# A change to a kernel

A Trainium2 kernel in raw Bass for eight cores. Each change is traced through the code before it is run; then its result is given, and at the end why.

## The inputs

From the reference program:

~~~python
kernel_name = 'mk_seq_postln_d1_jaxref_1024_1f0ce2'
~~~

The reference program's inputs, by name, type and shape, before any split over the cores:

~~~text
L0_attn_x: float32 [4, 4096, 1024]
L0_attn_W_in: float32 [1024, 1024]
L0_attn_b_in: float32 [1024]
L0_attn_B_mat: float32 [1024, 16]
L0_attn_C_mat: float32 [16, 1024]
L0_attn_W_B: float32 [1024, 1024]
L0_attn_b_B: float32 [1024]
L0_attn_W_D: float32 [1024, 1024]
L0_attn_b_D: float32 [1024]
L0_attn_W_out: float32 [1024, 1024]
L0_attn_b_out: float32 [1024]
L0_attn_W_ig: float32 [1024, 16]
L0_attn_b_ig: float32 [16]
L0_attn_W_fg: float32 [1024, 16]
L0_attn_b_fg: float32 [16]
L0_attn_gamma: float32 [1024]
L0_attn_beta: float32 [1024]
L0_ffn_w1: float32 [4096, 1024]
L0_ffn_conv_w: float32 [4096, 1, 3]
L0_ffn_conv_b: float32 [4096]
L0_ffn_w2: float32 [1024, 4096]
~~~

## The kernel

This version passes the check below. Parts that the changes do not touch are left out, as marked.

~~~python
import contextlib
import numpy as np
import ml_dtypes
import concourse.bass as bass
import concourse.mybir as mybir
from concourse.bass_utils import run_bass_kernel_spmd
F32 = mybir.dt.float32
BF16 = mybir.dt.bfloat16
I16 = mybir.dt.int16
F8 = mybir.dt.float8e4
AF = mybir.ActivationFunctionType
OP = mybir.AluOpType
AX = mybir.AxisListType.X
B, T, H, S, DH = 4, 4096, 1024, 16, 4096
EXT = T // 2 + 4
EXTP = 2176
EPS = 1e-5
NT = (EXT + 127) // 128
GM = 80
AW = 256
AWM = EXT - 7 * AW
NAG = 8
SW = 4 * AWM
RS = 5
NU = 32
NPRE = 8
GW = 256
NG = (T // 2) // GW
HW = GW + 2
NP = 16
RING = 48
MXP = 4
DQP = 10
QUANT_AT = {5: 0, 6: 1, 8: 2, 9: 3, 11: 4, 12: 5, 14: 6, 15: 7}
NSTEP = NP * (NG + 2) + 3
RQW = 384
def agroup(g):
    g0 = g * AW
    g1 = EXT if g == NAG - 1 else g0 + AW
    return g0, g1 - g0
def tile_group(t):
    g = min(t // 2, NAG - 1)
    return g, t - 2 * g
def tile_rows(t):
    return min(EXT, (t + 1) * 128) - t * 128
def group_tiles(g):
    return range(2 * g, 2 * g + 2) if g < NAG - 1 else range(2 * g, NT)
def tern_at(slot):
    k = slot - 16
    if 0 <= k < 2 * NU:
        return "t1", 1 + k // NU, k % NU
    p, m = divmod(slot - T2_SLOT, 8)
    k = 6 * p + m - 1
    if p >= 0 and 1 <= m <= 6 and k < 2 * NU:
        return "t2", 1 + k // NU, k % NU
    return None
T2_SLOT = 24 + 2 * NU
FIN_SLOT = 16 + 2 * NU
def build_stream():
    s = [("xo", 0, 0), ("xo", 0, 1)]
    s += [("w", 0, c) for c in range(8)]
    s += [("bt", 0, c) for c in range(8)] + [("it", 0, c) for c in range(8)]
    s += [("xq", i, h) for i in range(NPRE) for h in range(2)]
    s += [("w", 1, c) for c in range(8)]
    for slot in range(8, 24 * NAG):
        g, r = divmod(slot, 24)
        if r in (10, 12) and g + 1 < NAG:
            s.append(("xo", g + 1, (r - 10) // 2))
        if slot < 16:
            s.append(("w", 2, slot - 8))
        if tern_at(slot):
            s.append(tern_at(slot))
    return s
STREAM = build_stream()
PLACE = {item: i for i, item in enumerate(STREAM)}
def unit_block(w, i):
    return ((i // 4) * 128, (i % 4) * 1024) if w == 1 else (i * 128, 0)
TILE_SLOTS = {0: 0, 9: 1}
def tile_piece(slot, off):
    g, r = divmod(slot, 24)
    if g < NAG:
        for first, si in TILE_SLOTS.items():
            if r - off == first and g >= 1:
                return 2 * (g - 1) + si
        return None
    v = slot - 24 * NAG - off
    return 2 * (NAG - 1) + v // 9 if v >= 0 and v % 9 == 0 and v // 9 < 3 else None
NSLOT = 24 * NAG
LADDER_STEPS = 30
def build_nc():
    nc = bass.Bass("TRN2", target_bir_lowering=False)
    def din(name, shape, dt=F32):
        return nc.dram_tensor(name, shape, dt, kind="ExternalInput").ap()
    x_tm = din("x_tm", [EXT, H])
    xo_fm = din("xo_fm", [NAG * 2 * 128, SW])
    xq_fm = din("xq_fm", [NPRE * 2 * 128, SW])
    W_in = din("W_in", [H, H])
    W_D = din("W_D", [H, H])
    W_out = din("W_out", [H, H])
    W_in_T = din("W_in_T", [H, H])
    W_B_T = din("W_B_T", [H, H])
    B_cols = din("B_cols", [128, 8 * S])
    ig_cols = din("ig_cols", [128, 8 * S])
    fg_cols = din("fg_cols", [128, 8 * S])
    C_ext = din("C_ext", [81, H])
    b_in_cols = din("b_in_cols", [128, 8])
    b_B_cols = din("b_B_cols", [128, 8])
    b_out_cols = din("b_out_cols", [128, 8])
    b_gate = din("b_gate", [GM, 1])
    gamma_b = din("gamma_b", [128, H])
    beta_b = din("beta_b", [128, H])
    convw = din("convw", [128, 3 * 32])
    convb = din("convb", [128, 32])
    w1t_f = din("w1t_f", [H, DH])
    w2t_f = din("w2t_f", [DH, H])
    qmask = din("qmask", [128, NT])
    hsel = din("hsel", [GM, 1])
    id_f32 = din("id_f32", [128, 128])
    hs_init = din("hs_init", [81, AWM], BF16)
    out_tm = nc.dram_tensor("out_tm", [T // 2, H], F32, kind="ExternalOutput").ap()
    w1q_hbm = nc.dram_tensor("w1q_hbm", [H, DH], F8, kind="Internal").ap()
    w2q_hbm = nc.dram_tensor("w2q_hbm", [DH, H], F8, kind="Internal").ap()
    r1_hbm = nc.dram_tensor("r1_hbm", [EXT, H], F32, kind="Internal").ap()
    r1q_hbm = nc.dram_tensor("r1q_hbm", [EXTP, H], BF16, kind="Internal").ap()
    root = contextlib.ExitStack()
    st_b = contextlib.ExitStack()
    st_c = contextlib.ExitStack()
    def psum(stack, name, shape):
        return stack.enter_context(nc.psum_tensor(name, shape, F32))
    def sem(name):
        return root.enter_context(nc.semaphore(name))
    SIZES = {"small": 3616, "win": 32768, "wdx": 32768 + 16640, "wout": 32768,
# ... lines 133 to 138 left out
    def at(reg, name, shape, dt=F32):
        size = 4 if dt == F32 else 1 if dt == F8 else 2
        for n in shape[1:]:
            size *= n
        t = nc.alloc_sbuf_tensor_at(name, shape, dt, offset=fill[reg])
        fill[reg] += (size + 31) // 32 * 32
        assert fill[reg] <= start[reg] + SIZES[reg], (name, reg)
        return t
    s_idf = at("small", "s_idf", [128, 128])
    s_mean = at("small", "s_mean", [128, 2])
    dqcols = at("small", "dqcols", [128, NT])
    s_convw = at("small", "s_convw", [128, 3 * 32])
    s_convb = at("small", "s_convb", [128, 32])
# ... lines 152 to 154 left out
    tcl = [at("small", f"tcl{i}", [128, 12]) for i in range(2)]
    s_qmask = at("small", "s_qmask", [128, NT])
    s_qm127 = at("small", "s_qm127", [128, NT])
    s_hsel = at("small", "s_hsel", [GM, 1])
    s_ones = at("small", "s_ones", [128, 128])
# ... lines 160 to 183 left out
    CA = at("mid", "CA", [81, H], BF16)
# ... lines 185 to 259 left out
    tr_pe = sem("tr_pe")
    lad_v = sem("lad_v")
    lad_a = sem("lad_a")
    lad_g = sem("lad_g")
# ... lines 264 to 298 left out
    NEARLY, NMID, NLATE = 4, 12, 2
    LV, LA, LG = 11, 3, 12
    OC = 7
    def wait_loaded(eng, *item):
        i = PLACE[item]
        eng.wait_ge(st_ld[i % RS], 16 * (i // RS + 1))
    def wait_used(eng, *item):
        i = PLACE[item]
        eng.wait_ge(st_free[i % RS], i // RS + 1)
    def buf(*item):
        return stream[PLACE[item] % RS]
    def freed(*item):
        return st_free[PLACE[item] % RS]
    def wait_slot(eng, n):
        if n < 4:
            return
        g, r = divmod(n - 4, 24)
        ph, m = divmod(r, 8)
        eng.wait_ge((xp_ev, y_ev, z_ev)[ph], g * 8 + m + 1)
    def wait_stream_done(eng):
        for item in STREAM[-RS:]:
            wait_used(eng, *item)
    def wait_attention(eng, ph):
        eng.wait_ge(attn_mm, 24 * (NAG - 1) + 8 * (ph + 1))
    def wait_ladder(eng):
        eng.wait_ge(lad_v, LV * NT)
        eng.wait_ge(lad_a, LA * NT)
        eng.wait_ge(lad_g, LG * NT)
        eng.wait_ge(r1_st, 16 * NT)
        eng.wait_ge(r1q_st, 16 * (NT + 1))
    def x_index(kind, g, h):
        if kind == "xq":
            return 2 + 2 * g + h
        return h if g == 0 else 16 + 2 * g + h
    def gate_item(kind, g):
        if kind == "xq":
            return 1 + g, (1 + g) % 2, 1 + g % 2
        return (0, 0, 0) if g == 0 else (NPRE + g, 0, g % 2)
    def scan_index(kind, g):
        return g if kind == "xq" else NPRE + g
    def sp_tern_store(sp, w, i):
        k = (w - 1) * NU + i
        r0, c0 = unit_block(w, i)
        sp.wait_ge(t2_cast, k + 1)
        sp.dma_start(out=(w1q_hbm, w2q_hbm)[w - 1][r0:r0 + 128, c0:c0 + 1024],
                     in_=tb[k % 4][:]).then_inc(tb_st[k % 4], 16)
    def sp_consts_mid(sp):
        for dst, src in ((s_idf, id_f32), (s_hsel, hsel), (s_qmask, qmask), (bbc, b_B_cols),
                         (bgate, b_gate), (s_boutc, b_out_cols), (hsA[0], hs_init),
                         (hsA[1], hs_init), (s_convw, convw), (s_convb, convb)):
            sp.dma_start(out=dst[:], in_=src[:]).then_inc(c_mid, 16)
        sp.dma_start(out=xtm[0:81, :], in_=C_ext[:]).then_inc(c_mid, 16)
        sp.dma_start(out=CA[0:1, 0:AWM], in_=hs_init[1:2, :]).then_inc(c_mid, 16)
    def sp_consts_late(sp):
        sp.dma_start(out=s_gamb[:], in_=gamma_b[:]).then_inc(c_late, 16)
        sp.dma_start(out=s_betb[:], in_=beta_b[:]).then_inc(c_late, 16)
# ... lines 355 to 378 left out
    def sp_group_r1q(sp, g):
        a0 = g * GW
        if g >= 2:
            sp.wait_ge(m1_mm, NP * (g - 1))
        sp.wait_ge(r1q_st, 16 * (2 * g + 4))
        for c in range(8):
            sp.dma_start(out=r1qg[g % 2][:, c * RQW:(c + 1) * RQW],
                         in_=r1q_hbm[a0:a0 + RQW, c * 128:(c + 1) * 128],
                         transpose=True).then_inc(r1t_ld[g % 2], 16)
    def sp_stage_c(sp):
# ... lines 389 to 402 left out
        for qd in range(4):
            d = w2q[:, qd * 8 * H:(qd + 1) * 8 * H].rearrange("p (c t) -> p c t", c=8)
            sp.dma_start(out=d, in_=w2q_hbm[qd * 1024:(qd + 1) * 1024, :].rearrange(
                "(c p) t -> p c t", p=128)).then_inc(w2_ld, 16)
        for L in range(1, NG + 2):
            g2 = L - 2
            if g2 == 0:
                wait_ladder(sp)
            for tn in (2 * g2, 2 * g2 + 1) if g2 >= 0 else ():
                if tn >= 2:
                    sp.wait_ge(out_st[tn % 2], 16 * (tn // 2))
                sp.dma_start(out=o_t[tn % 2][:], in_=r1_hbm[tn * 128 + 2:tn * 128 + 130, :]
                             ).then_inc(r1g_ld[tn % 2], 16)
            if L + 1 < NG:
                sp_group_r1q(sp, L + 1)
            for tn in (2 * g2, 2 * g2 + 1) if g2 >= 0 else ():
                sp.wait_ge(o_nrm, tn + 1)
                sp.dma_start(out=out_tm[tn * 128:(tn + 1) * 128, :], in_=o_t[tn % 2][:]
                             ).then_inc(out_st[tn % 2], 16)
        for i in range(2):
            sp.wait_ge(out_st[i], 16 * NG)
    def pe_fold_b(pe, c):
        wait_loaded(pe, "bt", 0, c)
        for nh in range(2):
            mm = pe.matmul(ps_tr[0:S, nh * 512:(nh + 1) * 512], bmt[:, c * S:(c + 1) * S],
                           buf("bt", 0, c)[:, nh * 512:(nh + 1) * 512],
                           start=(c == 0), stop=(c == 7))
        mm.then_inc(freed("bt", 0, c), 1)
# ... lines 431 to 485 left out
    def pe_transposes(pe, t):
        g, si = tile_group(t)
        uw = tile_rows(t)
        pe.wait_ge(z_ev, 8 * (g + 1))
        if t >= 1:
            pe.wait_ge(lad_v, LV * (t - 1) + 4)
        for m in range(8):
            c0 = m * AWM + si * 128
            tr = pe.transpose(ps_tr[0:uw, m * 128:(m + 1) * 128],
                              zS[g % 2][:, c0:c0 + uw], s_idf[:])
        tr.then_inc(tr_pe, 1)
    def pe_chunk(pe, slot):
        g, r = divmod(slot, 24)
        ph, m = divmod(r, 8)
        g0, w = agroup(g)
        od = ps_a[:, (slot % 4) * 512:(slot % 4) * 512 + w]
# ... lines 502 to 504 left out
            wc = k * H + m * 128
            if m == 0:
                if g == 0:
                    wait_used(pe, "w", ph, k)
                if ph == 0 and k % 4 == 0:
                    pe.wait_ge(x_hi, x_index("xo", g, k // 4) + 1)
                    wait_used(pe, "xo", g, k // 4)
                elif ph > 0:
                    pe.wait_ge((xp_lo, y_lo)[ph - 1], g * 8 + k + 1)
            mh = src_h[:, k * AWM:k * AWM + w]
            ml = src_l[:, k * AWM:k * AWM + w]
            pe.matmul(od, W_hi[ph][:, wc:wc + 128], mh, start=(k == 0), stop=False)
            pe.matmul(od, W_hi[ph][:, wc:wc + 128], ml, start=False, stop=False)
            mm = pe.matmul(od, W_lo[ph][:, wc:wc + 128], mh,
                           start=False, stop=(k == 7 and ph != 1))
        if ph == 1:
            if m == 0:
                pe.wait_ge(hs_lo, g + 1)
                pe.wait_ge(ca_hi, 4)
            mm = pe.matmul(od, CA[:, m * 128:(m + 1) * 128], hsA[g % 2][:, 0:w],
                           start=False, stop=True)
        mm.then_inc(attn_mm, 1)
    def pe_stage_b(pe):
        pe_chunk(pe, 0)
        pe.wait_ge(c_early, 16 * NEARLY)
        for c in range(8):
            pe_fold_b(pe, c)
            if c in (1, 3, 5):
                pe_chunk(pe, (c + 1) // 2)
        pe.nop().then_inc(gt_mm, 1)
        pe_chunk(pe, 4)
        pe.wait_ge(c_mid, 16 * NMID)
        pe_fold_rest(pe)
        pe_gates(pe, "xo", 0)
        for i in range(NPRE):
            pe_gates(pe, "xq", i)
        for slot in range(8, NSLOT):
            pe_chunk(pe, slot)
            if tile_piece(slot, 0) is not None:
                pe_transposes(pe, tile_piece(slot, 0))
            g, r = divmod(slot, 24)
            if r == 20 and g + 1 < NAG:
                pe_gates(pe, "xo", g + 1)
            if slot == FIN_SLOT:
                pe.wait_ge(fin_v, 1)
                pe.matmul(ps_g[1][:, 0:2], s_ones[:], tsum[:], start=True, stop=True
                          ).then_inc(fin_mm, 1)
    def pe_m2(pe, g, j):
        si, r = divmod(j, 64)
        nh, c = divmod(r, 32)
        tn = 2 * g + si
        if j < 32 and c % 4 == 0:
            pe.wait_ge(q_cast, 8 * g + c // 4 + 1)
            if g == 0:
                pe.wait_ge(w2_ld, 16 * 4)
        if c == 0 and tn >= 1:
            pe.wait_ge(o_ev, 2 * (tn - 1) + nh + 1)
        mm = pe.matmul(ps_o[:, nh * 512:(nh + 1) * 512],
                       hq_b[g % 2][:, c * GW + si * 128:c * GW + si * 128 + 128],
                       w2q[:, c * H + nh * 512:c * H + nh * 512 + 512],
                       start=(c == 0), stop=(c == 31))
        if c == 31:
            mm.then_inc(m2_mm, 1)
    def pe_m1(pe, L, p):
        n = NP * L + p
        if n >= 2:
            pe.wait_ge(h_ev, n - 1)
        if p == 0:
            pe.wait_ge(r1t_ld[L % 2], 128 * (L // 2 + 1))
        if L == 0 and p % 4 == 0:
            pe.wait_ge(w1_ld[p // 4], 16)
        for i in range(2):
            m = 2 * p + i
            for c in range(8):
                mm = pe.matmul(ps_m1[n % 2][:, i * 512:i * 512 + HW],
                               w1q[:, c * DH + m * 128:c * DH + m * 128 + 128],
                               r1qg[L % 2][:, c * RQW + 1:c * RQW + 1 + HW],
                               start=(c == 0), stop=(c == 7))
        mm.then_inc(m1_mm, 1)
    def pe_dq(pe, g):
        pe.wait_ge(lad_g, LG * (2 * g + 3))
        if g >= 2:
            pe.wait_ge(mx_v, 3 * (g - 2) + 1)
        for t, c0, c1 in ((2 * g, 1, 128), (2 * g + 1, 0, 128), (2 * g + 2, 0, 3)):
            o = (t - 2 * g) * 128 + c0 - 1
            mm = pe.matmul(ps_t[:, o:o + c1 - c0],
                           dqcols[:, t:t + 1].to_broadcast([128, 128]), s_idf[:, c0:c1],
                           start=True, stop=True)
        mm.then_inc(dq_mm, 1)
    def pe_stage_c(pe):
        pe.wait_ge(z_ev, 8 * NAG)
        pe.wait_ge(gate_sg, 2 * (NPRE + NAG))
        pe.wait_ge(gate_u, NPRE + NAG)
        pe.wait_ge(fin_v, 2)
        pe_dq(pe, 0)
        for i in range(NP * (NG + 2)):
            L, p = divmod(i, NP)
            q, g2 = L - 1, L - 2
            if tile_piece(NSLOT + i, 0) is not None:
                pe_transposes(pe, tile_piece(NSLOT + i, 0))
            if i == 2 * NP:
                pe.wait_ge(lad_v, LV * NT)
            if g2 >= 0:
                for j in range(8 * p, 8 * p + 8):
                    pe_m2(pe, g2, j)
            if p == MXP + 1 and 0 <= q < NG:
                pe.wait_ge(mx_v, 3 * q + 2)
                if q >= 1:
                    pe.wait_ge(q_v, 8 * q)
                for si in range(2):
                    mm = pe.matmul(ps_s[:, si * 128:(si + 1) * 128],
                                   acol[q % 2][:, 4 + si:5 + si].to_broadcast([128, 128]),
                                   s_idf[:], start=True, stop=True)
                mm.then_inc(s2_bc, 1)
            if L < NG:
                pe_m1(pe, L, p)
            if p == DQP and L + 1 < NG:
                pe_dq(pe, L + 1)
            if p == MXP and 0 <= q < NG:
                pe.wait_ge(h_max, (NP + 1) * (q + 1))
                pe.wait_ge(dq_cp, min(L, NG - 1) + 1)
                for si in range(2):
                    tr = pe.transpose(ps_t[:, si * 128:(si + 1) * 128],
                                      rmax[:, si * 128:(si + 1) * 128], s_idf[:])
                tr.then_inc(mx_tr, 1)
    def dve_lo_stream(v, kind, g, h):
        slot = g % 2 if kind == "xo" else (g + 1) % 2
        s_ = slice(h * SW, (h + 1) * SW)
        v.wait_ge(x_hi, x_index(kind, g, h) + 1)
        v.tensor_sub(X_lo[slot][:, s_], buf(kind, g, h)[:], X_hi[slot][:, s_]
                     ).then_inc(freed(kind, g, h), 1)
    def dve_lo_weight(v, wi, c):
        s_ = slice(c * H, (c + 1) * H)
        v.wait_ge(w_hi, wi * 8 + c + 1)
        v.tensor_sub(W_lo[wi][:, s_], buf("w", wi, c)[:, 0:H], W_hi[wi][:, s_]
                     ).then_inc(freed("w", wi, c), 1)
    def dve_u(v, kind, g):
        n, bank, st = gate_item(kind, g)
        w = agroup(g)[1] if kind == "xo" else AW
        u = gs[st][64:80, AWM:AWM + w]
        v.wait_ge(gate_sg, 2 * n + 2)
        if kind == "xq" and g >= 2:
            v.wait_ge(scan_v, scan_index("xq", g - 2) + 1)
        if kind == "xo" and g >= 1:
            v.wait_ge(scan_v, scan_index("xo", g - 1) + 1)
        v.scalar_tensor_tensor(u, ps_g[bank][0:S, 0:w], bG[0:S, :], gs[st][32:48, 0:w],
                               OP.add, OP.mult).then_inc(gate_u, 1)
    def dve_scan(v, kind, g):
        n, bank, st = gate_item(kind, g)
        k = scan_index(kind, g)
        w = agroup(g)[1] if kind == "xo" else AW
        if kind == "xq" and g == 0:
            init = 0.0
        elif kind == "xo" and g == 0:
            init = hs0[:]
        else:
            pst = 1 + (g - 1) % 2 if kind == "xq" else gate_item("xo", g - 1)[2]
            pw = AW
            init = gs[pst][0:S, pw - 1:pw]
            v.wait_ge(scan_v, k)
        v.wait_ge(gate_u, n + 1)
        if kind == "xo" and g >= 2:
            v.wait_ge(hs_lo, g - 1)
        v.tensor_tensor_scan(gs[st][0:S, 0:w], gs[st][64:80, 0:w],
                             gs[st][64:80, AWM:AWM + w], init, OP.mult, OP.add
                             ).then_inc(scan_v, 1)
    def dve_hs_lo(v, g):
        w = agroup(g)[1]
        v.wait_ge(hs_hi, 2 * g + 2)
        v.tensor_sub(hsA[g % 2][32:48, 0:w], gs[g % 2][0:S, 0:w], hsA[g % 2][0:S, 0:w]
                     ).then_inc(hs_lo, 1)
    def dve_start(v):
        v.memset(s_ones[:], 1.0).then_inc(setup_v, 1)
        v.memset(dqcols[:], 0.0).then_inc(setup_v, 1)
        v.memset(s_mhalf[:], -0.5).then_inc(setup_v, 1)
        v.memset(ab[:, 0:8 * GM], 0.0).then_inc(setup_v, 1)
        v.memset(q_b[:], 0.0).then_inc(pad_v, 1)
        for h in range(2):
            dve_lo_stream(v, "xo", 0, h)
        for c in range(8):
            dve_lo_weight(v, 0, c)
        v.wait_ge(c_mid, 16 * NMID)
        v.tensor_scalar(s_qm127[:], s_qmask[:], 127.0, None, OP.mult).then_inc(setup_v, 1)
        v.wait_ge(setup_v, 5)
        v.wait_ge(c_early, 16 * NEARLY)
        v.wait_ge(ca_hi, 3)
        v.tensor_sub(CA[64:81, :], xtm[64:81, :], t_s[64:81, :].bitcast(BF16)[:, 0:H]
                     ).then_inc(ca_hi, 1)
        Gv = ab[:, 0:8 * GM].rearrange("p (c t) -> p c t", c=8)
        v.tensor_copy(Gv[:, :, 32:48], wigt[:].rearrange("p (c t) -> p c t", c=8)
                      ).then_inc(g_fill, 1)
        v.tensor_copy(Gv[:, :, 64:80], wfgt[:].rearrange("p (c t) -> p c t", c=8)
                      ).then_inc(g_fill, 1)
        for slot in range(5):
            dve_slot(v, slot)
        v.wait_ge(gt_tr, 1)
        v.tensor_copy(Gv[:, :, 0:16], ps_g[0][:, 0:8 * S].rearrange("p (c t) -> p c t", c=8)
                      ).then_inc(g_fill, 1)
        dve_slot(v, 5)
# ... lines 704 to 738 left out
    def dve_tile(v, slot):
        t = tile_piece(slot, 1)
        if t is not None:
            e, b = tile_rows(t), LV * t
            v.wait_ge(tr_pe, t + 1)
            if t >= 1:
                v.wait_ge(lad_g, LG * t)
            for h in range(2):
                v.bn_stats(bst[0][0:e, h * 6:(h + 1) * 6], ps_tr[0:e, h * 512:(h + 1) * 512]
                           ).then_inc(lad_v, 1)
            v.wait_ge(lad_v, b + 2)
            v.bn_aggr(mv[0][0:e, :], bst[0][0:e, :].rearrange("p (c s) -> p c s", c=2)
                      ).then_inc(lad_v, 1)
        t = tile_piece(slot, 2)
        if t is not None:
            e, b = tile_rows(t), LV * t
            v.wait_ge(lad_v, b + 3)
            if t >= 1:
                v.wait_ge(lad_a, LA * (t - 1) + 2)
            v.scalar_tensor_tensor(t_s[0:e, :], ps_tr[0:e, :], mv[0][0:e, 0:1],
                                   s_gamb[0:e, :], OP.subtract, OP.mult).then_inc(lad_v, 1)
        t = tile_piece(slot, 3)
        if t is not None:
            e, b = tile_rows(t), LV * t
            v.wait_ge(lad_v, b + 4)
            v.wait_ge(lad_g, LG * t + 3)
            v.scalar_tensor_tensor(t_s[0:e, :], t_s[0:e, :], lc[0:e, 1:2], xtm[0:e, :],
                                   OP.mult, OP.add).then_inc(lad_v, 1)
        t = tile_piece(slot, 4)
        if t is not None:
            e, b = tile_rows(t), LV * t
            v.wait_ge(lad_v, b + 5)
            for h in range(2):
                v.bn_stats(bst[1][0:e, h * 6:(h + 1) * 6], t_s[0:e, h * 512:(h + 1) * 512]
                           ).then_inc(lad_v, 1)
            v.wait_ge(lad_v, b + 7)
            v.bn_aggr(mv[1][0:e, :], bst[1][0:e, :].rearrange("p (c s) -> p c s", c=2)
                      ).then_inc(lad_v, 1)
        t = tile_piece(slot, 7)
        if t is not None:
            e = tile_rows(t)
            v.wait_ge(lad_a, LA * t + 1)
            v.tensor_reduce(lc[0:e, 6:7], ab[0:e, :], AX, OP.max).then_inc(lad_v, 1)
        t = tile_piece(slot, 8)
        if t is not None:
            e = tile_rows(t)
            v.wait_ge(lad_g, LG * t + 9)
            v.reciprocal(lc[0:e, 9:10], lc[0:e, 8:9]).then_inc(lad_v, 1)
        t = tile_piece(slot, 9)
        if t is not None:
# ... lines 789 to 792 left out
            v.tensor_scalar(q_i[0:e, :], t_s[0:e, :], mv[1][0:e, 0:1], lc[0:e, 11:12],
                            OP.subtract, OP.mult).then_inc(lad_v, 1)
    def dve_unit(v, slot):
        u = tern_at(slot - 1)
        if u and u[0] == "t2":
            k = (u[1] - 1) * NU + u[2]
            v.wait_ge(t2_sc, k + 1)
            if k >= 2:
                v.wait_ge(t2_cast, k - 1)
            v.tensor_scalar(tk[k % 2][:], buf(*u)[:, 0:1024], 1.49, -1.49, OP.min, OP.max
                            ).then_inc(freed(*u), 1)
    def dve_beside(v, slot):
        g, r = divmod(slot, 24)
        if r in (11, 13) and g + 1 < NAG:
            dve_lo_stream(v, "xo", g + 1, (r - 11) // 2)
# ... lines 808 to 826 left out
    def dve_slot(v, slot):
        g, r = divmod(slot, 24)
        ph, m = divmod(r, 8)
        g0, w = agroup(g)
        s_ = slice(m * AWM, m * AWM + w)
# ... lines 832 to 859 left out
    def dve_stage_b(v):
        dve_start(v)
        v.wait_ge(c_late, 16 * NLATE)
        for slot in range(8, NSLOT):
            dve_slot(v, slot)
    def dve_conv(v, n):
        p = n % NP
        for i in range(2):
            m = 2 * p + i
            k = 2 * n + i
            h = hpre[n % 2][:, i * HW:(i + 1) * HW]
            sa = sc_a[n % 2][:, i * GW:(i + 1) * GW]
            v.wait_ge(conv_a, k + 1)
            v.scalar_tensor_tensor(sa, h[:, 0:GW], s_cw[:, m:m + 1], sa, OP.mult, OP.add
                                   ).then_inc(conv_c, 1)
        for i in range(2):
            m = 2 * p + i
            k = 2 * n + i
            h = hpre[n % 2][:, i * HW:(i + 1) * HW]
            sa = sc_a[n % 2][:, i * GW:(i + 1) * GW]
            v.wait_ge(conv_c, k + 1)
            v.scalar_tensor_tensor(sa, h[:, 2:2 + GW], s_cw[:, 64 + m:65 + m], sa, OP.mult,
                                   OP.add).then_inc(conv_d, 1)
    def dve_evict(v, L, p):
        n = NP * L + p
        v.wait_ge(m1_mm, n + 1)
        if p == 0:
            v.wait_ge(dq_cp, L + 1)
        if n >= 2:
            v.wait_ge(conv_a, 2 * (n - 1))
            v.wait_ge(conv_d, 2 * (n - 1))
        v.scalar_tensor_tensor(
            hpre[n % 2][:].rearrange("p (c t) -> p c t", c=2),
            ps_m1[n % 2][:].rearrange("p (c t) -> p c t", c=2)[:, :, 0:HW], 1.0,
            dqs[L % 2][:, None, :].to_broadcast([128, 2, HW]),
            OP.mult, OP.mult).then_inc(h_ev, 1)
    def dve_mx(v, q):
        ac = acol[q % 2]
        v.wait_ge(mx_tr, q + 1)
        v.tensor_reduce(ac[:, 0:2], ps_t[:, 0:GW].rearrange("p (c t) -> p c t", c=2),
                        AX, OP.max).then_inc(mx_v, 1)
        v.wait_ge(mx_v, 3 * q + 1)
        v.reciprocal(ac[:, 2:4], ac[:, 0:2]).then_inc(cw_v, 1)
        v.wait_ge(cw_v, 2 + q)
        v.tensor_scalar(ac[:, 4:6], ac[:, 2:4], 127.0, None, OP.mult).then_inc(mx_v, 1)
        v.tensor_scalar(ac[:, 6:8], ac[:, 0:2], s_mean[:, 1:2], 1.0 / 127.0, OP.mult,
                        OP.mult).then_inc(mx_v, 1)
    def dve_quant(v, q, j):
        J = 8 * q + j
        c0 = (J % 12) * 1024
        if j == 0:
            v.wait_ge(s2_bc, q + 1)
        if J >= 2:
            v.wait_ge(q_cast, J - 1)
        v.wait_ge(conv_s, NP * q + 2 * j + 2)
        v.scalar_tensor_tensor(
            hq_i[J % 2][:].rearrange("p (c t) -> p c t", c=4),
            hact[:, c0:c0 + 1024].rearrange("p (c t) -> p c t", c=4), 1.0,
            ps_s[:, None, 0:GW].to_broadcast([128, 4, GW]),
            OP.mult, OP.mult).then_inc(q_v, 1)
    def dve_max(v, L, p):
        n = NP * L + p
        v.wait_ge(h_abs, n + 1)
        c = (NP + 1) * L + p
        if p == 0:
            if L >= 1:
                v.wait_ge(h_max, c)
            v.tensor_scalar(rmax2[:], habs[n % 2][:], 1e-5, None, OP.max
                            ).then_inc(h_max, 1)
        else:
            v.wait_ge(h_max, c)
            v.tensor_tensor(rmax2[:], rmax2[:], habs[n % 2][:], op=OP.max
                            ).then_inc(h_max, 1)
        if p == NP - 1:
            v.wait_ge(h_max, c + 1)
            if L >= 1:
                v.wait_ge(mx_tr, L)
            v.tensor_tensor(rmax[:], rmax2[:, 0:GW], rmax2[:, GW:2 * GW], op=OP.max
                            ).then_inc(h_max, 1)
    def dve_o_half(v, tn, nh):
        g, si = divmod(tn, 2)
        s_ = slice(nh * 512, (nh + 1) * 512)
        v.wait_ge(m2_mm, 2 * tn + nh + 1)
        if nh == 0:
            v.wait_ge(r1g_ld[tn % 2], 16 * (tn // 2 + 1))
            if tn >= 2:
                v.wait_ge(o_nrm, tn - 1)
        v.scalar_tensor_tensor(o_t[tn % 2][:, s_], ps_o[:, s_], acol[g % 2][:, 6 + si:7 + si],
                               o_t[tn % 2][:, s_], OP.mult, OP.add,
                               accum_out=tcl[tn % 2][:, nh:nh + 1]).then_inc(o_ev, 1)
    def dve_stage_c(v):
        wait_stream_done(v)
        wait_attention(v, 2)
        v.wait_ge(t2_cast, 2 * NU)
        for i in range(4):
            v.wait_ge(tb_st[i], 16 * 2 * NU // 4)
        v.tensor_scalar(s_cw[:, 0:96], s_convw[:, 0:96], s_mean[:, 0:1], None, OP.mult
                        ).then_inc(cw_v, 1)
        v.wait_ge(cw_v, 1)
        for i in range(NSTEP):
            L, p = divmod(i, NP)
            q = L - 1
            if p == MXP + 1 and 0 <= q < NG:
                dve_mx(v, q)
            if p in QUANT_AT and 0 <= q < NG:
                dve_quant(v, q, QUANT_AT[p])
            if i < NP * NG:
                dve_evict(v, L, p)
            if 1 <= i <= NP * NG:
                dve_conv(v, i - 1)
            if 2 <= i <= NP * NG + 1:
                dve_max(v, *divmod(i - 2, NP))
            k = (i - 4) // 4 - 2 * NP // 4
            if i % 4 == 0 and 0 <= k < 4 * NG:
                dve_o_half(v, k // 2, k % 2)
            if i < LADDER_STEPS:
                dve_tile(v, NSLOT + i)
    def act_hi_stream(a, kind, g, h):
        slot = g % 2 if kind == "xo" else (g + 1) % 2
        s_ = slice(h * SW, (h + 1) * SW)
        wait_loaded(a, kind, g, h)
        if kind == "xq" and g == 1:
            a.wait_ge(attn_mm, 8)
            a.wait_ge(gate_mm, 1)
        elif kind == "xq" and g >= 2:
            a.wait_ge(gate_mm, gate_item("xq", g - 2)[0] + 1)
        elif kind == "xo" and g == 1:
            a.wait_ge(gate_mm, gate_item("xq", 6)[0] + 1)
        elif kind == "xo" and g >= 2:
            a.wait_ge(attn_mm, 24 * (g - 1))
        a.activation(X_hi[slot][:, s_], buf(kind, g, h)[:], AF.Copy).then_inc(x_hi, 1)
    def act_hi_weight(a, wi, c):
        wait_loaded(a, "w", wi, c)
        a.activation(W_hi[wi][:, c * H:(c + 1) * H], buf("w", wi, c)[:, 0:H], AF.Copy
                     ).then_inc(w_hi, 1)
    def act_gates(a, kind, g):
        n, bank, st = gate_item(kind, g)
        w = agroup(g)[1] if kind == "xo" else AW
        a.wait_ge(gate_mm, n + 1)
        if kind == "xq" and g >= 2:
            a.wait_ge(scan_v, scan_index("xq", g - 2) + 1)
        if kind == "xo" and g >= 1:
            a.wait_ge(scan_v, scan_index("xo", g - 1))
        for r in (slice(32, 48), slice(64, 80)):
            a.activation(gs[st][r, 0:w], ps_g[bank][r, 0:w], AF.Sigmoid, bias=bG[r, :]
                         ).then_inc(gate_sg, 1)
    def act_hs_hi(a, g):
        w = agroup(g)[1]
        a.wait_ge(scan_v, scan_index("xo", g) + 1)
        if g >= 2:
            a.wait_ge(attn_mm, 24 * (g - 2) + 16)
        for r in (0, 64):
            a.activation(hsA[g % 2][r:r + S, 0:w], gs[g % 2][0:S, 0:w], AF.Copy
                         ).then_inc(hs_hi, 1)
    def act_xtm_load(a, t):
        if t >= 1:
            a.wait_ge(lad_v, LV * (t - 1) + 5)
        else:
            a.wait_ge(ca_hi, 4)
        e = tile_rows(t)
        a.dma_start(out=xtm[0:e, :], in_=x_tm[t * 128:t * 128 + e, :]).then_inc(xtm_ld, 16)
    def act_start(a):
        for dst, src in ((s_binc, b_in_cols), (bmt, B_cols), (wigt, ig_cols), (wfgt, fg_cols)):
            a.dma_start(out=dst[:], in_=src[:]).then_inc(c_early, 16)
        act_hi_stream(a, "xo", 0, 0)
        act_hi_stream(a, "xo", 0, 1)
        for c in range(8):
            act_hi_weight(a, 0, c)
        a.wait_ge(c_mid, 16 * NMID)
        a.activation(CA[0:32, :], xtm[0:32, :], AF.Copy).then_inc(ca_hi, 1)
        a.activation(CA[32:64, :], xtm[32:64, :], AF.Copy).then_inc(ca_hi, 1)
        a.activation(t_s[64:81, :].bitcast(BF16)[:, 0:H], xtm[64:81, :], AF.Copy
                     ).then_inc(ca_hi, 1)
        for slot in range(4):
            act_slot(a, slot)
        a.wait_ge(gt_mm, 1)
        wait_used(a, "bt", 0, 7)
        a.wait_ge(ca_hi, 4)
        a.activation(t_s[0:S, :], ps_tr[0:S, :], AF.Copy).then_inc(gt_ev, 1)
        for slot in range(4, 8):
            act_slot(a, slot)
        wait_used(a, "it", 0, 7)
        a.wait_ge(gt_tr, 1)
        a.activation(t_s[0:GM, :], ps_tr[0:GM, :], AF.Copy).then_inc(wgt_ev, 1)
        a.wait_ge(wgt_tr, 1)
        a.activation(WG_hi[:].rearrange("p (c t) -> p c t", c=2),
                     ps_tr[:].rearrange("p (c t) -> p c t", c=2)[:, :, 0:4 * GM], AF.Copy
                     ).then_inc(wg_hi, 1)
        for i in range(NPRE):
            act_hi_stream(a, "xq", i, 0)
            act_hi_stream(a, "xq", i, 1)
            if i == 0:
                act_gates(a, "xo", 0)
            else:
                act_gates(a, "xq", i - 1)
        act_gates(a, "xq", NPRE - 1)
        for c in range(8):
            if c == 4:
                act_hs_hi(a, 0)
            act_hi_weight(a, 1, c)
    def act_tile(a, slot):
        t = tile_piece(slot, 4)
        if t is not None and t + 1 < NT:
            act_xtm_load(a, t + 1)
        t = tile_piece(slot, 6)
        if t is not None:
            e = tile_rows(t)
            a.wait_ge(lad_g, LG * t + 6)
# ... lines 1068 to 1072 left out
        if t is not None:
            e = tile_rows(t)
            a.wait_ge(lad_v, LV * t + 9)
            a.wait_ge(lad_g, LG * t + 7)
            a.activation(ab[0:e, :], t_s[0:e, :], AF.Identity, bias=lc[0:e, 5:6],
# ... lines 1078 to 1082 left out
        if t is not None:
            e = tile_rows(t)
            a.wait_ge(lad_v, LV * t + 11)
            a.wait_ge(r1q_st, 16 * (t + 1))
            a.activation(q_b[0:e, :], q_i[0:e, :], AF.Copy).then_inc(lad_a, 1)
# ... lines 1088 to 1090 left out
    def act_beside(a, slot):
        g, r = divmod(slot, 24)
        if r in (10, 12) and g + 1 < NAG:
            act_hi_stream(a, "xo", g + 1, (r - 10) // 2)
# ... lines 1095 to 1105 left out
            wait_loaded(a, *u)
            d = buf(*u)[:, 0:1024]
            if u[0] == "t1":
                a.activation(d, d, AF.Abs, accum_out=tacc[:, k:k + 1]).then_inc(freed(*u), 1)
            else:
                if k == 0:
                    a.wait_ge(fin_v, 3)
                a.activation(d, d, AF.Identity, scale=trec[:, u[1] - 1:u[1]]
                             ).then_inc(t2_sc, 1)
        act_tile(a, slot)
    def act_slot(a, slot):
        g, r = divmod(slot, 24)
        ph, m = divmod(r, 8)
        g0, w = agroup(g)
        s_ = slice(m * AWM, m * AWM + w)
        c = g * 8 + m
        if ph == 0:
            a.wait_ge(xp_ev, c + 1)
            a.activation(pB_h[:, s_], zS[g % 2][:, s_], AF.Copy).then_inc(xp_hi, 1)
        elif ph == 1:
            od = ps_a[:, (slot % 4) * 512:(slot % 4) * 512 + w]
            a.wait_ge(attn_mm, slot + 1)
            if c >= 2:
                a.wait_ge(y_lo, c - 1)
            a.activation(yf[m % 2][:, 0:w], od, AF.Tanh).then_inc(y_ev, 1)
            a.wait_ge(y_ev, c + 1)
            a.activation(X_hi[g % 2][:, s_], yf[m % 2][:, 0:w], AF.Copy).then_inc(y_hi, 1)
        act_beside(a, slot)
    def act_stage_b(a):
        act_start(a)
        a.wait_ge(pad_v, 1)
        a.dma_start(out=r1q_hbm[EXT:EXTP, :], in_=q_b[0:EXTP - EXT, :]
                    ).then_inc(r1q_st, 16)
        for slot in range(8, NSLOT):
            act_slot(a, slot)
    def act_tap(a, n):
        p = n % NP
        a.wait_ge(h_ev, n + 1)
        if n >= 2:
            a.wait_ge(conv_s, n - 1)
        for i in range(2):
            m = 2 * p + i
            a.activation(sc_a[n % 2][:, i * GW:(i + 1) * GW],
                         hpre[n % 2][:, i * HW + 1:i * HW + 1 + GW], AF.Identity,
                         bias=s_convb[:, m:m + 1], scale=s_cw[:, 32 + m:33 + m]
                         ).then_inc(conv_a, 1)
    def act_silu(a, n):
        c0 = (n % (RING // 2)) * 2 * GW
        a.wait_ge(conv_d, 2 * n + 2)
        if n >= RING // 2:
            a.wait_ge(q_v, (n - RING // 2) // 2 + 1)
            a.wait_ge(h_abs, n - RING // 2 + 1)
        a.activation(hact[:, c0:c0 + 2 * GW], sc_a[n % 2][:], AF.Silu).then_inc(conv_s, 1)
        a.wait_ge(conv_s, n + 1)
        if n >= 2:
            a.wait_ge(h_max, (NP + 1) * ((n - 2) // NP) + (n - 2) % NP + 1)
        a.activation(habs[n % 2][:], hact[:, c0:c0 + 2 * GW], AF.Abs).then_inc(h_abs, 1)
    def act_cast(a, q, j):
        J = 8 * q + j
        a.wait_ge(q_v, J + 1)
        if q >= 2 and j == 0:
            a.wait_ge(m2_mm, 4 * (q - 1))
        a.activation(hq_b[q % 2][:, j * 1024:(j + 1) * 1024], hq_i[J % 2][:], AF.Copy
                     ).then_inc(q_cast, 1)
    def act_o_square(a, tn):
        a.wait_ge(o_ev, 2 * tn + 2)
        if tn >= 1:
            a.wait_ge(o_sq, tn)
        a.activation(sq_t[:], o_t[tn % 2][:], AF.Square, accum_out=tcl[tn % 2][:, 2:3]
                     ).then_inc(o_sq, 1)
    def act_o_norm(a, tn):
        a.wait_ge(o_col, OC * (tn + 1))
        a.activation(o_t[tn % 2][:], o_t[tn % 2][:], AF.Identity, bias=tcl[tn % 2][:, 9:10],
                     scale=tcl[tn % 2][:, 8:9]).then_inc(o_nrm, 1)
    def act_dq(a, g):
        a.wait_ge(dq_mm, g + 1)
        if g >= 2:
            a.wait_ge(h_ev, NP * (g - 1))
        a.activation(dqs[g % 2][:], ps_t[:, 0:HW], AF.Copy).then_inc(dq_cp, 1)
    def act_stage_c(a):
        wait_stream_done(a)
        wait_attention(a, 2)
        a.wait_ge(t2_cast, 2 * NU)
        a.wait_ge(cw_v, 1)
        for i in range(NSTEP):
            L, p = divmod(i, NP)
            q = L - 1
            if i == 0:
                act_dq(a, 0)
            if i < NP * NG:
                act_tap(a, i)
            if 1 <= i <= NP * NG:
                act_silu(a, i - 1)
            if p in QUANT_AT and 0 <= q < NG:
                act_cast(a, q, QUANT_AT[p])
            tn = (i - 9) // 8 - 2 * NP // 8
            if i % 8 == 1 and 0 <= tn < 2 * NG:
                act_o_square(a, tn)
            tn = (i - 10) // 8 - 2 * NP // 8
            if i % 8 == 2 and 0 <= tn < 2 * NG:
                act_o_norm(a, tn)
            if p == DQP + 1 and L + 1 < NG:
                act_dq(a, L + 1)
            if i < LADDER_STEPS:
                act_tile(a, NSLOT + i)
            if i == LADDER_STEPS:
                wait_ladder(a)
    def pool_lo_stream(gp, kind, g, h):
        slot = g % 2 if kind == "xo" else (g + 1) % 2
        s_ = slice(h * SW, (h + 1) * SW)
        gp.wait_ge(x_hi, x_index(kind, g, h) + 1)
        gp.tensor_sub(X_lo[slot][:, s_], buf(kind, g, h)[:], X_hi[slot][:, s_]
                      ).then_inc(freed(kind, g, h), 1)
    def pool_tile(gp, slot):
        t = tile_piece(slot, 0)
        if t is not None:
            e = tile_rows(t)
            gp.wait_ge(xtm_ld, 16 * (t + 1))
            gp.tensor_tensor(xtm[0:e, :], xtm[0:e, :], s_betb[0:e, :], op=OP.add
                             ).then_inc(lad_g, 1)
        t = tile_piece(slot, 2)
        if t is not None:
            e, b = tile_rows(t), LG * t
            gp.wait_ge(lad_v, LV * t + 3)
            gp.tensor_scalar(lc[0:e, 0:1], mv[0][0:e, 1:2], EPS, None, OP.add
                             ).then_inc(lad_g, 1)
            gp.wait_ge(lad_g, b + 2)
            gp.tensor_tensor(lc[0:e, 1:2], lc[0:e, 0:1], s_mhalf[0:e, :], op=OP.pow
                             ).then_inc(lad_g, 1)
        t = tile_piece(slot, 5)
        if t is not None:
            e, b = tile_rows(t), LG * t
            gp.wait_ge(lad_v, LV * t + 8)
            gp.tensor_scalar(lc[0:e, 2:3], mv[1][0:e, 1:2], EPS, None, OP.add
                             ).then_inc(lad_g, 1)
            gp.wait_ge(lad_g, b + 4)
            gp.tensor_tensor(lc[0:e, 3:4], lc[0:e, 2:3], s_mhalf[0:e, :], op=OP.pow
                             ).then_inc(lad_g, 1)
            gp.tensor_scalar(lc[0:e, 4:5], mv[1][0:e, 0:1], -1.0, None, OP.mult
                             ).then_inc(lad_g, 1)
            gp.wait_ge(lad_g, b + 6)
            gp.tensor_tensor(lc[0:e, 5:6], lc[0:e, 4:5], lc[0:e, 3:4], op=OP.mult
                             ).then_inc(lad_g, 1)
        t = tile_piece(slot, 7)
        if t is not None:
            e, b = tile_rows(t), LG * t
            gp.wait_ge(lad_v, LV * t + 9)
            gp.tensor_tensor(lc[0:e, 7:8], lc[0:e, 6:7], lc[0:e, 3:4], op=OP.mult
                             ).then_inc(lad_g, 1)
            gp.wait_ge(lad_g, b + 8)
            gp.tensor_scalar(lc[0:e, 8:9], lc[0:e, 7:8], 1e-5, None, OP.max
                             ).then_inc(lad_g, 1)
            gp.wait_ge(lad_g, b + 9)
            gp.tensor_scalar(dqcols[0:e, t:t + 1], lc[0:e, 8:9], 1.0 / 127.0, None, OP.mult
                             ).then_inc(lad_g, 1)
        t = tile_piece(slot, 8)
        if t is not None:
            e, b = tile_rows(t), LG * t
            gp.wait_ge(lad_v, LV * t + 10)
            gp.tensor_tensor(lc[0:e, 10:11], lc[0:e, 9:10], lc[0:e, 3:4], op=OP.mult
                             ).then_inc(lad_g, 1)
            gp.wait_ge(lad_g, b + 11)
            gp.tensor_tensor(lc[0:e, 11:12], lc[0:e, 10:11], s_qm127[0:e, t:t + 1],
                             op=OP.mult).then_inc(lad_g, 1)
    def pool_stage_b(gp):
        for i in range(NPRE):
            pool_lo_stream(gp, "xq", i, 1)
        gp.wait_ge(setup_v, 5)
        gp.wait_ge(c_late, 16 * NLATE)
        for slot in range(8, NSLOT + LADDER_STEPS):
            pool_tile(gp, slot)
            u = tern_at(slot - 1)
            if u and u[0] == "t2":
                k = (u[1] - 1) * NU + u[2]
                wait_used(gp, *u)
                if k >= 4:
                    gp.wait_ge(tb_st[k % 4], 16 * (k // 4))
                gp.tensor_copy(tb[k % 4][:], tk[k % 2][:], saturate=False
                               ).then_inc(t2_cast, 1)
    def pool_stage_c(gp):
        for tn in range(2 * NG):
            c, b = tcl[tn % 2], OC * tn
            gp.wait_ge(o_ev, 2 * tn + 2)
            if tn >= 2:
                gp.wait_ge(o_nrm, tn - 1)
            gp.tensor_tensor(c[:, 3:4], c[:, 0:1], c[:, 1:2], op=OP.add).then_inc(o_col, 1)
            gp.wait_ge(o_col, b + 1)
            gp.tensor_scalar(c[:, 4:5], c[:, 3:4], -1.0 / H, None, OP.mult
                             ).then_inc(o_col, 1)
            gp.wait_ge(o_col, b + 2)
            gp.tensor_tensor(c[:, 5:6], c[:, 4:5], c[:, 4:5], op=OP.mult).then_inc(o_col, 1)
            gp.wait_ge(o_sq, tn + 1)
            gp.tensor_scalar(c[:, 6:7], c[:, 2:3], 1.0 / H, EPS, OP.mult, OP.add
                             ).then_inc(o_col, 1)
            gp.wait_ge(o_col, b + 4)
# ... lines 1301 to 1309 left out
        def _(sp):
            sp_stage_b(sp)
            sp_stage_c(sp)
        @block.tensor
        def _(pe):
            pe_stage_b(pe)
            pe_stage_c(pe)
        @block.vector
        def _(v):
            dve_stage_b(v)
            dve_stage_c(v)
        @block.scalar
        def _(a):
            act_stage_b(a)
            act_stage_c(a)
        @block.gpsimd
        def _(gp):
            pool_stage_b(gp)
            pool_stage_c(gp)
    root.close()
    return nc
_NC_CACHE = {}
def _get_nc():
    if "nc" not in _NC_CACHE:
        _NC_CACHE["nc"] = build_nc()
    return _NC_CACHE["nc"]
def make_in_maps(inputs):
    f32 = np.float32
    K_EXT = EXT
    x = np.asarray(inputs["L0_attn_x"], f32)
    W_in = np.ascontiguousarray(inputs["L0_attn_W_in"], f32)
    W_B = np.ascontiguousarray(inputs["L0_attn_W_B"], f32)
    W_D = np.ascontiguousarray(inputs["L0_attn_W_D"], f32)
# ... lines 1343 to 1359 left out
    def cols16(m):
        return np.ascontiguousarray(m.reshape(8, 128, S).transpose(1, 0, 2).reshape(128, 8 * S))
    def halves(m):
        n, t, _ = m.shape
        m = m.transpose(0, 2, 1).reshape(n, 2, 4, 128, t).transpose(0, 1, 3, 2, 4)
        return np.ascontiguousarray(m.reshape(n * 2 * 128, 4 * t))
# ... lines 1366 to 1394 left out
    for c in range(8):
# ... lines 1396 to 1410 left out
        m["xq_fm"] = halves(xq)
        m["qmask"] = np.ascontiguousarray(qm.reshape(NT, 128).T)
        m["hsel"] = np.full((GM, 1), float(half), f32)
        in_maps.append(m)
    return in_maps
def kernel(**inputs):
    nc = _get_nc()
    in_maps = make_in_maps(inputs)
    res = run_bass_kernel_spmd(nc, in_maps, core_ids=list(range(8)))
    out = np.empty((B, T, H), np.float32)
    for c in range(8):
        b, half = c // 2, c % 2
        out[b, half * 2048:(half + 1) * 2048] = res.results[c]["out_tm"]
    return out
~~~

## The check

Each version is built for the chip and then run in the instruction-level simulator with its race detector on. The run must end, and the outputs must be finite and agree with the reference within bounds. A version can fail by a data race, a semaphore race, a deadlock, NaN or inf, wrong values, a read of memory that it has not written, or a refusal by the build. The simulator fills memory that was never written with NaN and refuses most reads of bytes that still belong to an earlier tile. The race detector takes semaphore waits and drains, with what follows from them, as order. Queue order serves between TensorE's matmuls and transposes, except in the row-tile case below; on another engine it does not order a compute instruction's write after an earlier compute instruction's read, whatever the distance. It also counts as data races, when nothing orders them, two engines on one PSUM bank and 32-partition quadrant, reads included; two matmuls from different row tiles of one tiling mode into one bank and quadrant; and two Pool instructions in which different Q7 cores both read or both write the same 16 partitions, the cores being counted from each operand's start partition. A wait on an engine's compute instruction covers its earlier compute instructions. Most reads of SBUF or PSUM bytes last written under another tensor's name are refused, padding included.

## Change 1, to the kernel above

~~~diff
--- before.py
+++ after.py
@@ -32,7 +32,8 @@
 MXP = 4
 DQP = 10
 QUANT_AT = {5: 0, 6: 1, 8: 2, 9: 3, 11: 4, 12: 5, 14: 6, 15: 7}
-NSTEP = NP * (NG + 2) + 3
+M2S = NP + 12
+NSTEP = M2S + NP * NG + 3
 RQW = 384
 def agroup(g):
     g0 = g * AW
@@ -597,15 +598,15 @@
         pe.wait_ge(gate_u, NPRE + NAG)
         pe.wait_ge(fin_v, 2)
         pe_dq(pe, 0)
-        for i in range(NP * (NG + 2)):
+        for i in range(M2S + NP * NG):
             L, p = divmod(i, NP)
-            q, g2 = L - 1, L - 2
+            q, (g2, p2) = L - 1, divmod(i - M2S, NP)
             if tile_piece(NSLOT + i, 0) is not None:
                 pe_transposes(pe, tile_piece(NSLOT + i, 0))
-            if i == 2 * NP:
-                pe.wait_ge(lad_v, LV * NT)
+            if i == M2S:
+                pe.wait_ge(lad_v, LV * (NT - 1) + 4)
             if g2 >= 0:
-                for j in range(8 * p, 8 * p + 8):
+                for j in range(8 * p2, 8 * p2 + 8):
                     pe_m2(pe, g2, j)
             if p == MXP + 1 and 0 <= q < NG:
                 pe.wait_ge(mx_v, 3 * q + 2)
@@ -969,7 +970,7 @@
                 dve_conv(v, i - 1)
             if 2 <= i <= NP * NG + 1:
                 dve_max(v, *divmod(i - 2, NP))
-            k = (i - 4) // 4 - 2 * NP // 4
+            k = (i - 4 - M2S) // 4
             if i % 4 == 0 and 0 <= k < 4 * NG:
                 dve_o_half(v, k // 2, k % 2)
             if i < LADDER_STEPS:
@@ -1198,11 +1199,11 @@
                 act_silu(a, i - 1)
             if p in QUANT_AT and 0 <= q < NG:
                 act_cast(a, q, QUANT_AT[p])
-            tn = (i - 9) // 8 - 2 * NP // 8
-            if i % 8 == 1 and 0 <= tn < 2 * NG:
+            tn = (i - M2S - 9) // 8
+            if (i - M2S) % 8 == 1 and 0 <= tn < 2 * NG:
                 act_o_square(a, tn)
-            tn = (i - 10) // 8 - 2 * NP // 8
-            if i % 8 == 2 and 0 <= tn < 2 * NG:
+            tn = (i - M2S - 10) // 8
+            if (i - M2S) % 8 == 2 and 0 <= tn < 2 * NG:
                 act_o_norm(a, tn)
             if p == DQP + 1 and L + 1 < NG:
                 act_dq(a, L + 1)
~~~

### Trace

1. The diff, hunk by hunk.
 - Constants: adds `M2S = NP + 12` = 28. `NSTEP` goes from 16*(8+2)+3 = 163 to 28+128+3 = 159.
 - `pe_stage_c`: the loop runs 156 steps instead of 160. `g2` and the new `p2` come from `divmod(i - M2S, NP)`. The `lad_v` wait moves from i = 32 to i = 28, with a smaller target. Touches `ps_o`, `hq_b`, `w2q`, `q_cast`, `w2_ld`, `o_ev` and `m2_mm`.
 - `dve_stage_c`: the step of `dve_o_half` shifts. Touches `ps_o`, `o_t`, `acol`, `tcl`, `m2_mm` and `o_ev`.
 - `act_stage_c`: the steps of `act_o_square` and `act_o_norm` shift. Touches `o_t`, `sq_t`, `tcl`, `o_sq` and `o_nrm`.

2. Constants. NG = 2048/256 = 8, NP = 16, EXT = 2052, NT = 2179//128 = 17. The last PE step is i = 155, where `divmod(127, 16)` = (7, 15), so g2 = 7 ends at j = 127. For i < 28 the floor division gives g2 = -1 or -2, so `if g2 >= 0` skips. Every (g2, p2) from (0,0) to (7,15) occurs once. The `p == MXP` work with q = 7 is at i = 132 and 133, both below 156. No work is dropped on PE.

3. Tail steps on DVE and ACT. DVE: `k = (i - 32) // 4` with i % 4 == 0 gives k = 0 at i = 32 and k = 31 at i = 156, below 159. ACT: `(i - 28) % 8 == 1` and `tn = (i - 37) // 8` give tn = 0 at i = 37 and tn = 15 at i = 157. The norm runs from i = 38 to i = 158. All 32 halves and 16 tiles are covered, which closes the question of lost trips.

4. The weakened ladder wait. Is `ps_tr` still read when the first m2 runs at i = 28? The target is 11*16 + 4 = 180. Tile 16 starts at v = 18. On DVE its piece 1 adds three to `lad_v` and piece 2 adds the fourth, at step 20, with `v.scalar_tensor_tensor(t_s[0:e, :], ps_tr[0:e, :], ...)`. That fourth increment belongs to the last printed read of `ps_tr`, since later pieces read `t_s`. The PSUM declarations, and so any sharing of banks with `ps_o`, are left out. Whatever the sharing is, 180 covers the printed ladder readers, and DVE meets it at step 20 without needing PE step 28.

5. The buffers of the shifted output work. `dve_o_half` for group g ends at i = 32 + 4*(4g+3) = 16g + 44 and reads `acol[g % 2]`. The next writer is `dve_mx(g+2)` at i = 16(g+3) + 5 = 16g + 53, later on the same engine. A tighter distance does not by itself order a write after a read; the path through `mx_tr`, `h_max` and PE would have to be followed. Since the shift moves the reads earlier relative to the writer, that path gets no worse. `ps_o` reuse waits on `o_ev >= 2*(tn-1) + nh + 1`, and `o_t` loads wait on `out_st` and `wait_ladder(sp)`; neither depends on the step number.

6. The moved m2 against the casts. Can PE at step 28 and after get its `hq_b` blocks? The wait is `if j < 32 and c % 4 == 0: pe.wait_ge(q_cast, 8 * g + c // 4 + 1)`. For g = 0:
 - i = 28: j = 0..7, needs `q_cast` 1 and 2.
 - i = 29: j = 8..15, needs 3 and 4.
 - i = 30: j = 16..23, needs 5 and 6.
 - i = 31: j = 24..31, needs 7 (c = 24) and 8 (c = 28).
 The casts are placed by `QUANT_AT` with L = 1: j = 0..7 at p = 5, 6, 8, 9, 11, 12, 14, 15, that is at ACT steps 21, 22, 24, 25, 27, 28, 30, 31. So PE needs at i = 28 the cast of step 22, at i = 29 that of step 25, at i = 30 that of step 28, and at i = 31 those of steps 30 and 31.

7. The first three steps. Is a cast of step 28 reachable for PE step 30? ACT step 28 begins with `act_tap(a, 28)`, which waits on `h_ev` 29, from `dve_evict` n = 28, which waits on `m1_mm` 29, from `pe_m1` at PE step 28. PE step 28 is finished before step 30, so no cycle forms. The same holds for PE 28 on step 22 and for PE 29 on step 25.

8. PE step 31. The cast j = 7 is on ACT step 31, the same index. Which comes first inside each engine's step?
 - PE: the `pe_m2` loop stands above `if L < NG: pe_m1(pe, L, p)`. With L = 1, p = 15, `pe_m1` is n = 31 and its `mm.then_inc(m1_mm, 1)` is the 32nd. It follows the wait for `q_cast` 8.
 - ACT: `if i < NP * NG: act_tap(a, i)` stands above `act_cast(a, q, QUANT_AT[p])`. The tap has `a.wait_ge(h_ev, n + 1)` = 32 and must pass before the cast that makes `q_cast` 8.
 - DVE: `dve_quant(v, 0, 7)` stands before `dve_evict`. Its waits are `q_cast` 6 and `conv_s` 16, both met earlier. Then `dve_evict(v, 1, 15)` waits `v.wait_ge(m1_mm, n + 1)` = 32, and only afterwards increments `h_ev` to 32.
 The chain is: PE waits for `q_cast` 8, made by ACT after `h_ev` 32, made by DVE after `m1_mm` 32, made by PE after the `q_cast` 8 wait. It closes on itself.

9. Can any increment break the chain? Printed increments of `q_cast` are only in `act_cast`, once per (q, j); of `h_ev` only in `dve_evict`; of `m1_mm` only in `pe_m1`, on the last matmul of each call. Before step 31, `q_cast` has reached 7, `h_ev` 31 and `m1_mm` 31, each one short. The Trainium skill's PE reorder window moves LDWEIGHTS ahead of in-flight matmuls, but matmuls start and complete in program order, so `pe_m1` n = 31 cannot run past the blocked matmul. Under the old offset of 32, PE needed `q_cast` 8 only at i = 35, behind n = 31; 28 moved it onto the same step.

10. The rest. SP's `wait_ladder` and its loads do not feed this chain, and Pool's `pool_stage_c` waits on `o_ev`. Left out are parts of `dve_slot`, `act_tile`, `pool_stage_c` and `sp_stage_c`; none is needed for the cycle. No new operand or space is added, so a build refusal has no ground here.

11. Weighing. The cycle is in program order and semaphore counts alone, so it holds on every schedule once group 0 reaches step 31. The shorter distances in step 5 are at most possible and come later. Forecast: the run stops with PE, ACT and DVE waiting on one another at step 31 of stage C.

Verdict before the run: it deadlocks (chance of passing: 3 in 100).

### Result

The version deadlocked.

~~~text
DeadlockException: Deadlock detected!
simulate(): machine quiescent with 5 timeline(s) still parked — deadlock:
  Core 0: ACT waits for DVE, DVE waits for PE, PE waits for ACT.
  Core 0: ACT is stuck at I-15326 (EventSemaphore, just before kernel.py:1149): h_ev (Sem169) is 31 and must be >= 32. DVE I-11988 (TensorScalarPtr, kernel.py:892) would add 1, but comes 3 instructions after I-11985, where DVE is stuck; 96 more instructions would add to it.
  Core 0: DVE is stuck at I-11985 (EventSemaphore, just before kernel.py:892): m1_mm (Sem168) is 31 and must be >= 32. PE I-7266 (Matmult, kernel.py:580) would add 1, but comes 22 instructions after I-7244, where PE is stuck; 96 more instructions would add to it.
  Core 0: PE is stuck at I-7244 (EventSemaphore, just before kernel.py:563): q_cast (Sem180) is 7 and must be >= 8. ACT I-15338 (Activation, kernel.py:1169) would add 1, but comes 12 instructions after I-15326, where ACT is stuck; 56 more instructions would add to it.
  Core 0: SP is stuck at I-737 (EventSemaphore, just before kernel.py:386): m1_mm (Sem168) is 31 and must be >= 32. PE I-7266 (Matmult, kernel.py:580) would add 1, but comes 22 instructions after I-7244, where PE is stuck; 96 more instructions would add to it.
  Core 0: PL is stuck at I-17213 (EventSemaphore, just before kernel.py:1292): o_ev (Sem182) is 0 and must be >= 2. DVE I-12018 (TensorScalarPtr, kernel.py:948) would add 1, but comes 33 instructions after I-11985, where DVE is stuck; 31 more instructions would add to it.
~~~

## Trying a fix

Step 8 found this cycle: PE at `q_cast` 7 of 8, ACT at `h_ev` 31 of 32, DVE at `m1_mm` 31 of 32. The repair must place the last m2 casts one step earlier than their use; offset 13 does so for every group.

~~~diff
--- before.py
+++ after.py
@@ -33,5 +33,5 @@
 DQP = 10
 QUANT_AT = {5: 0, 6: 1, 8: 2, 9: 3, 11: 4, 12: 5, 14: 6, 15: 7}
-M2S = NP + 12
+M2S = NP + 13
 NSTEP = M2S + NP * NG + 3
 RQW = 384
@@ -972,5 +972,5 @@
                 dve_max(v, *divmod(i - 2, NP))
             k = (i - 4 - M2S) // 4
-            if i % 4 == 0 and 0 <= k < 4 * NG:
+            if (i - M2S) % 4 == 0 and 0 <= k < 4 * NG:
                 dve_o_half(v, k // 2, k % 2)
             if i < LADDER_STEPS:
~~~

PE needs `q_cast` 8 at step 32, after `pe_m1` of step 31 has released the tap. `dve_o_half` must follow the odd offset, or its last half would fall on step 160, outside `NSTEP` = 160; now it runs from 33 to 157, and the last norm at 159. The `acol` reads stay covered by the `o_ev` wait at PE step 16g + 49, before the transpose at 16g + 52. Left-out PSUM placement is the remaining risk, a small one. Chance of passing: 90 in 100.

The patched version passed the check.

The run confirms that the circle is gone and the output is right; the version was not run on a chip. The patch cures the fault. It gives up one of the four steps gained: m2 starts at 29. "The repair must place the last m2 casts one step earlier than their use" is too strong: `pe_m1` above the `pe_m2` loop would also open the circle, by the printed lines, though no run tried that.

## Why change 1 failed

In-order instruction streams that wait in a circle never move, whatever the timing. That follows from the order of the printed lines and their semaphore counts. Before the change, the eighth cast of a group stood four steps ahead of its use on PE, so the `pe_m1` that its tap needed had already been issued.

A chip would hang too on the failing version (not run): these counts are fixed by the code, and the Trainium skill on debugging hangs names an unsatisfiable set of semaphore waits as a usual cause.

The trace in hindsight. The forecast was right. Step 8 decided it, by comparing the order inside step 31 on each engine, and step 9 gave the counts that the message prints; both hold. Step 11 is wrong to speak of "the shorter distances in step 5": the shift moves the `acol` reads four steps earlier, so the gap to the next `dve_mx` write grows from 5 steps to 9, and is 8 in the patched version. The verdict did not rest on it. Step 5 left the order of that write after the reads open ("would have to be followed"); the `o_ev` wait on PE ahead of the transpose supplies it. Step 4 left possible bank sharing with `ps_o` open because the declarations are left out. The patched version keeps the 180 wait, and the simulator raised nothing there; that pass does not show the left-out placement, and it is no run on a chip.

To carry over. When a consumer loop is moved to an earlier step of a software pipeline, compare each wait's step with its producer's step, and where the producer's step is the same or later, follow the order of the lines on every engine for a circle.
